# Gate and reciprocal-deviation broadcast moved from TensorE to DMA through DRAM, with uniform 97-token groups and a reordered step schedule

A Trainium2 kernel in raw Bass, reviewed for correctness before it was run.

## The reference

~~~python
import numpy as np
import jax
import jax.numpy as jnp
def _softmax(x, axis=-1):
    return jax.nn.softmax(x, axis=axis)
def _gelu(x):
    return jax.nn.gelu(x, approximate=True)
def _silu(x):
    return jax.nn.silu(x)
def _sigmoid(x):
    return jax.nn.sigmoid(x)
def _layernorm(x, axis=-1, eps=1e-05):
    m = jnp.mean(x, axis=axis, keepdims=True)
    v = jnp.var(x, axis=axis, keepdims=True)
    return (x - m) / jnp.sqrt(v + eps)
def _scatter_add(tgt, idx, src, axis=0):
    return tgt.at[idx].add(src)
def _segment_sum(src, seg, n):
    return jax.ops.segment_sum(src, seg, n)
kernel_name = 'mk_early_fusion_d1_tok_img512_r4_6033d2'
def setup_inputs(seed: int=0):
    np.random.seed(seed)
    _w = jnp.asarray
    def _rec_inputs():
        import jax
        import jax.numpy as jnp
        _rk = jax.random.key(seed)
        x = -0.000147625 + 0.999875 * jax.random.normal(jax.random.fold_in(_rk, 1), (64, 3, 224, 224), jnp.float32)
        txt = 0.00355565 + 0.408319 * jax.random.normal(jax.random.fold_in(_rk, 2), (64, 128, 128), jnp.float32)
        return (x, txt)
    x, txt = _rec_inputs()
    def _L0_tok_setup():
        import jax, jax.numpy as jnp
        import numpy as np
        N_PATCHES = 8
        PATCH = 28
        C = 3
        IN_D = C * PATCH * PATCH
        HID = 128
        SEQ = N_PATCHES * N_PATCHES + 1
        def _positional_embedding(seq_len, dim):
            i = np.arange(seq_len)[:, None].astype(np.float32)
            j = np.arange(dim)[None, :].astype(np.float32)
            ang = i / np.power(100000.0, j / dim)
            pe = np.where(j % 2 == 0, np.sin(ang), np.cos(ang))
            return jnp.asarray(pe, dtype=jnp.float32)
        key = jax.random.key(seed)
        k1, k2, k3, k4 = jax.random.split(key, 4)
        B = 64
        X = jax.random.normal(k1, (B, C, 224, 224), dtype=jnp.float32)
        bound = 1.0 / np.sqrt(IN_D)
        W = jax.random.uniform(k2, (HID, IN_D), minval=-bound, maxval=bound, dtype=jnp.float32)
        b = jax.random.uniform(k3, (HID,), minval=-bound, maxval=bound, dtype=jnp.float32)
        class_token = jax.random.uniform(k4, (1, HID), dtype=jnp.float32)
        pos_embed = _positional_embedding(SEQ, HID)
        return {'X': X, 'W': W, 'b': b, 'class_token': class_token, 'pos_embed': pos_embed}
    _L0_tok_all = _L0_tok_setup()
    _L0_tok_in = {k: v for k, v in _L0_tok_all.items() if k in ('W', 'b', 'class_token', 'pos_embed')}
    del _L0_tok_all
    def _L0_attn_setup():
        import jax, jax.numpy as jnp
        import numpy as np
        NUM_HEADS = 8
        NUM_GROUPS = 32
        EPS = 0.0001
        def group_norm(x, scale, bias):
            b, l, c = x.shape
            xg = x.reshape(b, l, NUM_GROUPS, c // NUM_GROUPS)
            mean = jnp.mean(xg, axis=(1, 3), keepdims=True)
            var = jnp.var(xg, axis=(1, 3), keepdims=True)
            xg = (xg - mean) * jax.lax.rsqrt(var + EPS)
            return xg.reshape(b, l, c) * scale + bias
        key = jax.random.key(seed)
        ks = jax.random.split(key, 6)
        bs, L, C = (4, 256, 128)
        hf = C // NUM_HEADS
        x = jax.random.normal(ks[0], (bs, L, C), dtype=jnp.float32)
        W_qkv = jax.random.normal(ks[1], (C, C * 2), dtype=jnp.float32) * (1.0 / C)
        gn_qkv_scale = jnp.ones((C * 2,), dtype=jnp.float32)
        gn_qkv_bias = jnp.zeros((C * 2,), dtype=jnp.float32)
        rel_emb = jax.random.normal(ks[2], (hf * 2, 2 * L - 1), dtype=jnp.float32) * (1.0 / hf)
        gn_out_scale = jnp.ones((C,), dtype=jnp.float32)
        gn_out_bias = jnp.zeros((C,), dtype=jnp.float32)
        return {'x': x, 'W_qkv': W_qkv, 'gn_qkv_scale': gn_qkv_scale, 'gn_qkv_bias': gn_qkv_bias, 'rel_emb': rel_emb, 'gn_out_scale': gn_out_scale, 'gn_out_bias': gn_out_bias}
    _L0_attn_all = _L0_attn_setup()
    _L0_attn_in = {k: v for k, v in _L0_attn_all.items() if k in ('W_qkv', 'gn_qkv_scale', 'gn_qkv_bias', 'rel_emb', 'gn_out_scale', 'gn_out_bias')}
    del _L0_attn_all
    def _L0_ffn_setup():
        import jax, jax.numpy as jnp
        import numpy as np
        K = 2
        key = jax.random.key(seed)
        ks = jax.random.split(key, 6)
        B, T, d, E, dff = (2, 512, 128, 8, 512)
        x = jax.random.normal(ks[0], (B, T, d), dtype=jnp.float32)
        Wg = jax.random.normal(ks[1], (d, E), dtype=jnp.float32) * 0.02
        W1 = jax.random.normal(ks[2], (E, d, dff), dtype=jnp.float32) * 0.02
        b1 = jnp.zeros((E, dff), dtype=jnp.float32)
        W2 = jax.random.normal(ks[3], (E, dff, d), dtype=jnp.float32) * 0.02
        b2 = jnp.zeros((E, d), dtype=jnp.float32)
        return {'x': x, 'Wg': Wg, 'W1': W1, 'b1': b1, 'W2': W2, 'b2': b2}
    _L0_ffn_all = _L0_ffn_setup()
    _L0_ffn_in = {k: v for k, v in _L0_ffn_all.items() if k in ('Wg', 'W1', 'b1', 'W2', 'b2')}
    del _L0_ffn_all
    return {'x': x, 'txt': txt, 'L0_tok_W': _L0_tok_in['W'], 'L0_tok_b': _L0_tok_in['b'], 'L0_tok_class_token': _L0_tok_in['class_token'], 'L0_tok_pos_embed': _L0_tok_in['pos_embed'], 'L0_attn_W_qkv': _L0_attn_in['W_qkv'], 'L0_attn_gn_qkv_scale': _L0_attn_in['gn_qkv_scale'], 'L0_attn_gn_qkv_bias': _L0_attn_in['gn_qkv_bias'], 'L0_attn_rel_emb': _L0_attn_in['rel_emb'], 'L0_attn_gn_out_scale': _L0_attn_in['gn_out_scale'], 'L0_attn_gn_out_bias': _L0_attn_in['gn_out_bias'], 'L0_ffn_Wg': _L0_ffn_in['Wg'], 'L0_ffn_W1': _L0_ffn_in['W1'], 'L0_ffn_b1': _L0_ffn_in['b1'], 'L0_ffn_W2': _L0_ffn_in['W2'], 'L0_ffn_b2': _L0_ffn_in['b2']}
def reference(x, txt, L0_tok_W, L0_tok_b, L0_tok_class_token, L0_tok_pos_embed, L0_attn_W_qkv, L0_attn_gn_qkv_scale, L0_attn_gn_qkv_bias, L0_attn_rel_emb, L0_attn_gn_out_scale, L0_attn_gn_out_bias, L0_ffn_Wg, L0_ffn_W1, L0_ffn_b1, L0_ffn_W2, L0_ffn_b2):
    import jax
    import jax.numpy as jnp
    def _L0_tok_ref(X, W, b, class_token, pos_embed):
        import jax, jax.numpy as jnp
        import numpy as np
        N_PATCHES = 8
        PATCH = 28
        C = 3
        IN_D = C * PATCH * PATCH
        HID = 128
        SEQ = N_PATCHES * N_PATCHES + 1
        def _positional_embedding(seq_len, dim):
            i = np.arange(seq_len)[:, None].astype(np.float32)
            j = np.arange(dim)[None, :].astype(np.float32)
            ang = i / np.power(100000.0, j / dim)
            pe = np.where(j % 2 == 0, np.sin(ang), np.cos(ang))
            return jnp.asarray(pe, dtype=jnp.float32)
        B = X.shape[0]
        patches = X.reshape(B, C, N_PATCHES, PATCH, N_PATCHES, PATCH)
        patches = patches.transpose(0, 2, 4, 1, 3, 5).reshape(B, N_PATCHES * N_PATCHES, IN_D)
        tokens = jnp.einsum('bpi,hi->bph', patches, W) + b
        cls = jnp.broadcast_to(class_token[None, :, :], (B, 1, HID))
        tokens = jnp.concatenate([cls, tokens], axis=1)
        return tokens * pos_embed[None, :, :]
    def _L0_attn_ref(x, W_qkv, gn_qkv_scale, gn_qkv_bias, rel_emb, gn_out_scale, gn_out_bias):
        import jax, jax.numpy as jnp
        import numpy as np
        NUM_HEADS = 8
        NUM_GROUPS = 32
        EPS = 0.0001
        def group_norm(x, scale, bias):
            b, l, c = x.shape
            xg = x.reshape(b, l, NUM_GROUPS, c // NUM_GROUPS)
            mean = jnp.mean(xg, axis=(1, 3), keepdims=True)
            var = jnp.var(xg, axis=(1, 3), keepdims=True)
            xg = (xg - mean) * jax.lax.rsqrt(var + EPS)
            return xg.reshape(b, l, c) * scale + bias
        bs, L, C = x.shape
        hf = C // NUM_HEADS
        qkv = x @ W_qkv
        qkv = group_norm(qkv, gn_qkv_scale, gn_qkv_bias)
        qkv = qkv.reshape(bs, L, NUM_HEADS, hf * 2).transpose((0, 2, 3, 1))
        q = qkv[:, :, :hf // 2]
        k = qkv[:, :, hf // 2:hf]
        v = qkv[:, :, hf:]
        rel_idx = jnp.arange(L)[:, None] - jnp.arange(L)[None, :] + (L - 1)
        rpe = rel_emb[:, rel_idx]
        rpe_q = rpe[:hf // 2]
        rpe_k = rpe[hf // 2:hf]
        rpe_v = rpe[hf:]
        logits = jnp.einsum('bhdi,bhdj->bhij', q, k) + jnp.einsum('bhdi,dij->bhij', q, rpe_k) + jnp.einsum('bhdi,dij->bhij', k, rpe_q)
        attn = jax.nn.softmax(logits, axis=3).astype(jnp.float32)
        wv = jnp.einsum('bhij,bhdj->bhdi', attn, v)
        wve = jnp.einsum('bhij,dij->bhdi', attn, rpe_v)
        out = (wv + wve).transpose((0, 3, 1, 2)).reshape(bs, L, C)
        return group_norm(out, gn_out_scale, gn_out_bias)
    def _L0_ffn_ref(x, Wg, W1, b1, W2, b2):
        import jax, jax.numpy as jnp
        import numpy as np
        K = 2
        logits = jnp.einsum('btd,de->bte', x, Wg)
        probs = jax.nn.softmax(logits, axis=-1)
        top_p, _top_i = jax.lax.top_k(probs, K)
        top_p = top_p / jnp.sum(top_p, axis=-1, keepdims=True)
        b2_sum = jnp.sum(b2, axis=0)
        out = jnp.zeros_like(x)
        for i in range(K):
            w_in = x * top_p[..., i:i + 1]
            h = jax.nn.gelu(jnp.einsum('btd,edf->ebtf', w_in, W1) + b1[:, None, None, :], approximate=False)
            out = out + jnp.einsum('ebtf,efd->btd', h, W2) + b2_sum
        return out
    h = _L0_tok_ref(x, L0_tok_W, L0_tok_b, L0_tok_class_token, L0_tok_pos_embed)
    h = jnp.concatenate([h, txt], axis=1)
    h = h + _L0_attn_ref(_layernorm(h, axis=-1), L0_attn_W_qkv, L0_attn_gn_qkv_scale, L0_attn_gn_qkv_bias, L0_attn_rel_emb, L0_attn_gn_out_scale, L0_attn_gn_out_bias)
    h = h + _L0_ffn_ref(_layernorm(h, axis=-1), L0_ffn_Wg, L0_ffn_W1, L0_ffn_b1, L0_ffn_W2, L0_ffn_b2)
    return h
_drawn_inputs = setup_inputs
def setup_inputs(seed=0):
    import zlib
    import numpy as np
    out = dict(_drawn_inputs(seed))
    spreads = {'L0_attn_gn_qkv_scale': (1.0, 0.2),
     'L0_attn_gn_qkv_bias': (0.0, 0.1),
     'L0_attn_gn_out_scale': (1.0, 0.2),
     'L0_attn_gn_out_bias': (0.0, 0.1),
     'L0_ffn_b1': (0.0, 0.1),
     'L0_ffn_b2': (0.0, 0.1)}
    factors = {}
    for name, (base, spread) in spreads.items():
        noise = np.random.default_rng([zlib.crc32(name.encode()), seed]).standard_normal(out[name].shape)
        drawn = base * np.exp(spread * noise) if base else spread * noise
        out[name] = jnp.asarray(drawn.astype(out[name].dtype))
    for name, factor in factors.items():
        out[name] = (out[name] * factor).astype(out[name].dtype)
    return out
~~~

## The kernel before

This version passed the check below.

Parts that the change does not touch are left out, as marked.

~~~python
from contextlib import ExitStack
import concourse.bass as bass
from concourse import mybir
F32 = mybir.dt.float32
F32R = mybir.dt.float32r
BF16 = mybir.dt.bfloat16
ACT = mybir.ActivationFunctionType
ALU = mybir.AluOpType
AX = mybir.AxisListType.X
P = 128
B, C_IN, IMG = 64, 3, 224
NP_, PATCH = 8, 28
NPATCH = NP_ * NP_
ROWS = C_IN * PATCH
TXT = 128
L = 1 + NPATCH + TXT
PAIRS = B // 2
T2 = 2 * L
H, HD, DK = 8, 16, 8
BH = 2 * H
OCT = 25
LP = 8 * OCT
RW = 2 * L - 1
GRP = 4
NG = (OCT + GRP - 1) // GRP
JC = [(0, 128), (128, L - 128)]
E, FF = 8, 512
NF = E * FF // P
RING = 8
LAG = 4
SUM_LAG = 2
GT = [(0, 97), (97, 97), (194, 96), (290, 96)]
GO = [0, 97, L, L + 96]
GW = 97
LN_EPS, GN_EPS = 1e-5, 1e-4
NB0 = 4
NT0 = B // NB0
QS0 = PATCH // 4
CO = {}
_at = 0
for _n, _w in (("ident", P), ("ones", P), ("cen", P), ("g8", P), ("g4", P), ("head", 2 * P), ("mask_bh", BH), ("mask_r", 8), ("mask_q", 8), ("place", HD + HD + HD)):
    CO[_n] = (_at, _w)
    _at += _w
NCONST = _at
EARLY = "txt mean1 var1 bc1 proj gmean gvar gaff nqk nv".split()
OUTPUT = "w2t ot otr ocopy".split()
SCHEDULE = (
    "c c vt qs0 am0 qs1 c c qs2 log0 am1 hkeep log1 qs3 log2 am2 txt log3 log4 log5 log6 am3 log7 log8 log9 log10 mean1 log11 log12 c qs4 var1 tr0 c c tr1 inv rel0 tr2 rel1 tr3 bc1 rel2 tr4 rel3 tr5 rel4 tr6 rel5 rel6 proj c pv0 rec0 gmean pv1 rec1 gvar place0 place1 c omean gaff c ovar c c c c c nqk c c oaff c c onorm c oh2 c c mean2 c c nv var2 top c gate c c gate2 c c bcast w2t w2t xin w2t a w2t ot a a otr hres ocopy"
).split()
AHEAD = SCHEDULE.count("a")
assert SCHEDULE.count("c") + AHEAD == NF and SCHEDULE.count("w2t") == LAG and AHEAD <= LAG
FILLS = (OCT + 1) // 2
QS = (0, 5, 10, 15, 20, OCT)
AM = (0, 7, 13, 19, OCT)
LOGS = 4
def piece_of(cuts, i):
    o = min(2 * i + 1, OCT - 1)
    return sum(o >= c for c in cuts[1:])
def is_first(t):
    return isinstance(t, int) and t == 0
def resident(nc, ctx):
    sb = lambda n, s: ctx.enter_context(nc.sbuf_tensor(n, s, F32))
    return dict(
# ... lines 64 to 75 left out
        rv_in=ctx.enter_context(nc.semaphore("rv_in")),
        w2_in=ctx.enter_context(nc.semaphore("w2_in")),
        const_in=ctx.enter_context(nc.semaphore("const_in")))
N_CONST = 16 * (13 + 8)
def patch_embed(nc, a, tok_scratch, R):
    with ExitStack() as ctx:
        sb = lambda n, s, d=F32: ctx.enter_context(nc.sbuf_tensor(n, s, d))
        sem = lambda n: ctx.enter_context(nc.semaphore(n))
# ... lines 84 to 88 left out
        ps = [ctx.enter_context(nc.psum_tensor(f"tok_ps{i}", [P, 512], F32)) for i in range(2)]
# ... lines 90 to 94 left out
        HALF = PATCH // 2
        X_ALL = 16 * C_IN * NB0
        def load(sp, i, slot):
            for b in range(NB0):
                for c in range(C_IN):
                    src = a["x"][bass.ds(i * NB0 + b, 1), c, :, :].rearrange("b (y r) w -> r (b y) w", r=PATCH)
                    dst = xt[c * PATCH:(c + 1) * PATCH, slot, b * NP_ * IMG:(b + 1) * NP_ * IMG]
                    sp.dma_start(dst.rearrange("r (y w) -> r y w", w=IMG), src).then_inc(x_in[slot], 16)
        def steps(slot, s0, s1):
            return xt[:, slot, :].rearrange("p (n s) -> p s n", s=PATCH)[:, s0:s1, :]
# ... lines 105 to 122 left out
        def _(pe):
            pe.wait_ge(w_in, 16)
            with pe.Fori(0, NT0 // 2) as k:
                for slot in range(2):
                    pe.wait_ge(tok_copied, k * 2 + slot + 1)
                    for s in range(PATCH):
                        if s % QS0 == 0:
                            half, part = divmod(s // QS0, 2)
                            pe.wait_ge((act_packed, dve_packed)[half], k * 4 + 2 * slot + part + 1)
                        m = nc.tensor.matmul(ps[slot][:, 0:n], wt[:, s, :], xs[:, slot, s, :], start=(s == 0), stop=(s == PATCH - 1))
                    m.then_inc(x_used, 1)
        @block.scalar
        def _(act):
            vec = R["vec"]
            for dst, src in [(R["con"][:, :], a["consts"]), (R["wq_z"][:, :], a["wq"]), (R["wk_z"][:, :], a["wk"]),
# ... lines 138 to 140 left out
                             (R["b2_s"][:, :], a["b2"])]:
                act.dma_start(dst, src).then_inc(R["const_in"], 16)
            for r in range(8):
                c0 = 126 - r
                act.dma_start(R["rw"][r:P - 7 + r:8, :], a["rel_rev"][:, c0:c0 + RW]).then_inc(R["const_in"], 16)
            def pack(k, slot):
                act.wait_ge(x_used, k * 2 + slot + 1)
# ... lines 148 to 150 left out
            def copy_tokens(k, slot):
                act.wait_ge(x_used, k * 2 + slot + 3)
                act.wait_ge(tok_out[slot], k * 16 + 16)
                nc.scalar.activation(tok[:, slot, :], ps[slot][:, 0:n], ACT.Copy).then_inc(tok_copied, 1)
                act.wait_ge(tok_copied, k * 2 + slot + 3)
                act.dma_start(tok_scratch[:, bass.ds(k * (2 * NB0) + slot * NB0, NB0), :],
# ... lines 157 to 171 left out
            nc.vector.memset(xs[64:P, 0, :, :], 0.0).then_inc(zeroed, 1)
            dve.sem_inc(tok_copied, 2)
            dve.sem_inc(x_used, 2)
            dve.wait_ge(zeroed, 2)
            for slot in range(2):
                dve.sem_inc(tok_out[slot], 16)
            with dve.Fori(0, NT0 // 2) as k:
                for slot in range(2):
                    dve.wait_ge(x_used, k * 2 + slot + 1)
                    dve.wait_ge(x_in[slot], k * X_ALL + X_ALL)
                    for s in (HALF, HALF + QS0):
                        nc.vector.tensor_copy(xs[0:ROWS, slot, s:s + QS0, :], steps(slot, s, s + QS0)).then_inc(dve_packed, 1)
def fused_block(nc, txt, w1, tok_scratch, u_scratch, r_scratch, out, R):
    with ExitStack() as ctx:
        sb = lambda n, s, d=F32: ctx.enter_context(nc.sbuf_tensor(n, s, d))
        sem = lambda n: ctx.enter_context(nc.semaphore(n))
        con, wq_z, wk_z, wv_s, vec, pos_s, wg_s, b1_s, b2_s, rv, w2_s, rw = (
            R[n] for n in "con wq_z wk_z wv_s vec pos_s wg_s b1_s b2_s rv w2_s rw".split())
        K = {n: con[:, a:a + w] for n, (a, w) in CO.items()}
        ident, ones, g8, g4 = K["ident"], K["ones"], K["g8"], K["g4"]
        b2x2 = sb("b2x2", [P, 1])
        half = sb("half", [P, 3])
        w1_hi = sb("w1_hi", [P, NF * P], F32R)
        w1_lo = sb("w1_lo", [P, NF * P], F32R)
        tok = sb("tok2", [P, 2, NPATCH])
# ... lines 197 to 209 left out
        a_bd = sb("a_bd", [P, OCT, BH, 8])
        mx = sb("mx", [P, 32])
        sm = sb("sm", [P, 2, 32])
        inv = sb("inv", [P, OCT, 8])
        lp = sb("lp", [P, OCT, L])
        pr = [sb(f"probs{c}", [P, OCT, BH, 8]) for c in range(2)]
        v_pad = [sb(f"v_pad{b}", [P, 2, H, 32]) for b in range(2)]
        top8 = sb("top8", [P, 4, 8])
        dl = sb("dl", [P, 8])
        wait_slot = sb("wait_slot", [P, 4])
        ep = sb("ep", [P, 8])
        r_bc = sb("r_bc", [P, T2])
        rs1, rs2 = sb("rs1", [P, 4]), sb("rs2", [P, 4])
        x_hi = sb("x_hi", [P, T2], F32R)
        x_lo = sb("x_lo", [P, T2], F32R)
        ratio = sb("ratio", [P, T2])
        hres = sb("hres", [P, T2])
        gelu1 = sb("gelu1", [P, RING, T2])
        gelu2 = sb("gelu2", [P, RING, T2])
        o_s = sb("o_s", [P, 4, P])
        wm = lp[:, :, 0:P].rearrange("p o (b r) -> p o b r", r=8)
        w1_st = [x[:, :, :, :].rearrange("p a b c -> p (a b c)")[:, 0:4 * FF] for x in pr]
        bank = [ctx.enter_context(nc.psum_tensor(f"bank{i}", [P, 512], F32)) for i in range(8)]
        zb, yb, lg, pv, misc = bank[0:2], bank[2], bank[3:5], bank[5:7], bank[7]
        lt = bank[3:7]
        LN = {"1": (misc, e1, e2, rs1), "2": (pv[0], t1, t2, rs2)}
        names = """w1_in w1_hi_ready w1_split setup_dve setup_pool setup_act tok_in txt_t h_ready qk_ready v_ready
            bn mv_ready gmean gspread gvar gve grstd affine_part affine norm q_spread a_spread a_masked u_out r_out log_ready max_done log_done
            vt v_copied tr_ready tr0_copied tr1_copied wm_done pv_done pv_ready inv_part inv_ready rec_done o_part obn omv omean ospread ovar ove orstd oaff_part oaffine
            onorm h2_ready logits top_done dl_ready e_ready e1_ready gap_ready p1_part p1_ready bcast_ready
            xp_done ffn_in xh_done gtmp otmp rel_ready z_ready z2_done g_done hres_done h_kept hs_done w2_done ot_ready o_t os_ready out_done""".split()
        S = {n: sem(n) for n in names}
        for n in ("const_in", "rv_in", "w2_in"):
            S[n] = R[n]
        for k in ("1", "2"):
            for n in ("mean", "delta", "square", "var", "vareps", "rstd", "rstd_bc", "x"):
                S[n + k] = sem(n + k)
        GS, GB, OS, OB, BT, CL = vec[:, 0:4], vec[:, 4:8], vec[:, 8:9], vec[:, 9:10], vec[:, 10:11], vec[:, 11:12]
        V2 = lambda t: t[:, 0:T2]
        block = ctx.enter_context(nc.Block())
        def turn(attend, mlp, end, n, late, early):
            f, ahead, w = AHEAD, 0, NF - LAG
# ... lines 252 to 274 left out
            with eng.Fori(0, PAIRS - 2) as n:
                turn(attend, mlp, end, n, n + 1, n + 2)
            turn(attend, mlp, end, PAIRS - 2, PAIRS - 1, None)
            turn(attend, mlp, end, PAIRS - 1, None, None)
        def ring_wait(eng, sem_, f, n):
            eng.wait_ge(sem_, n * NF + f + 1)
        @block.sync
        def _(sp):
            def tokens(t, spread_free=lambda: None):
                sp.dma_start(tok[:, :, :], tok_scratch[:, bass.ds(t * 2, 2), :]).then_inc(S["tok_in"], 16)
                spread_free()
                sp.dma_start(txt_s[:, :, :], txt[bass.ds(t * 2, 2), :, :].rearrange("b t c -> t b c")).then_inc(S["tok_in"], 16)
            def repeat_rstd(t):
                sp.wait_ge(S["rstd1"], t + 1)
                for k, (a, b) in enumerate(zip(GO, GO[1:] + [T2])):
                    sp.dma_start(r_scratch[a:b].unsqueeze(1), rs1[0:b - a, k:k + 1]).then_inc(S["r_out"], 16)
                sp.wait_ge(S["r_out"], t * 64 + 64)
                sp.dma_start(r_bc[:, :], r_scratch[0:T2].unsqueeze(0).broadcast_to([P, T2])).then_inc(S["rstd_bc1"], 16)
            def spread(t):
                repeat_rstd(t)
                sp.wait_ge(S["norm"], t * 4 + 2)
                for src, x in enumerate((k_f, q_f)):
                    sp.dma_start(u_scratch[src, :, :, :].rearrange("d b i -> b d i"), x[:, :]).then_inc(S["u_out"], 16)
                sp.wait_ge(S["u_out"], t * 32 + 32)
                sp.dma_start(a_rep[:, :, :], u_scratch[:, :, :, :].rearrange("s d b i -> (s d) (b i)").unsqueeze(1)
                             .broadcast_to([2 * DK, 8, BH * LP])).then_inc(S["a_spread"], 16)
            def store(n):
                sp.wait_ge(S["os_ready"], n * 2 + 4)
                for k, (a, w) in enumerate(GT):
                    sp.dma_start(out[bass.ds(n * T2 + a, w), :], o_s[0:w, k, :]).then_inc(S["out_done"], 16)
            tokens(0)
            for piece in range(2):
                sp.dma_start(w1_st[piece].rearrange("d (e f) -> d e f", f=FF),
                             w1[4 * piece:4 * piece + 4, :, :].rearrange("e d f -> d e f")).then_inc(S["w1_in"], 16)
            for t in range(2):
                sp.wait_ge(S["h_ready"], t * 2 + 2)
                tokens(t + 1, lambda: sp.wait_ge(S["log_ready"], t * FILLS) if t else None)
                spread(t)
            with sp.Fori(0, PAIRS - 3) as n:
                sp.wait_ge(S["h_ready"], n * 2 + 6)
                tokens(n + 3, lambda: sp.wait_ge(S["log_ready"], n * FILLS + 2 * FILLS))
                spread(n + 2)
                store(n)
            sp.wait_ge(S["log_ready"], (PAIRS - 1) * FILLS)
            spread(PAIRS - 1)
            store(PAIRS - 3)
            store(PAIRS - 2)
            store(PAIRS - 1)
            sp.wait_ge(S["out_done"], 64 * PAIRS + 64)
        @block.tensor
        def _(pe):
            mm = nc.tensor.matmul
            def w2_step(f, n):
                if f == 0:
                    pe.wait_ge(S["os_ready"], n * 2 + 2)
                    pe.wait_ge(S["w2_in"], 16)
                pe.wait_ge(S["hs_done"], n * NF + f + 1 + RING)
                mm(yb[:, 0:T2], w2_s[:, f, :], gelu1[:, f % RING, :], start=(f == 0), stop=(f == NF - 1)).then_inc(S["w2_done"], 1)
            def mlp(f, n):
                if f == 0:
# ... lines 335 to 341 left out
                if f == 0:
                    pe.wait_ge(S["ffn_in"], n * 2 + 2)
                mm(z, w1_hi[:, w], x_lo[:, :], start=False, stop=True).then_inc(S["z_ready"], 1)
                if f >= LAG:
                    w2_step(f - LAG, n)
# ... lines 347 to 354 left out
            def mean_of(k, t):
                pe.wait_ge(S["h_ready" if k == "1" else "h2_ready"], t * 2 + 2)
                src = h[:, :, :].rearrange("p b l -> p (b l)") if k == "1" else h2[:, :]
                mm(LN[k][0][:, 0:T2], ones if k == "1" else K["cen"], src, start=True, stop=True).then_inc(S["mean" + k], 1)
            def var_of(k, t):
                ps, _, sq, _ = LN[k]
                pe.wait_ge(S["square" + k], t + 1)
                for i, a in enumerate(GO):
                    m = mm(ps[0:GW, i:i + 1], sq[:, a:a + GW], ones[:, 0:1], start=True, stop=True)
                m.then_inc(S["var" + k], 1)
                if k == "2":
                    for i, a in enumerate(GO):
                        m = mm(pv[1][0:GW, 8 * i:8 * i + 8], t1[:, a:a + GW], wg_s[:, :], start=True, stop=True)
                    m.then_inc(S["logits"], 1)
            def broadcast(ps, cols):
                for i, a in enumerate(GO):
                    m = mm(ps[:, a:a + GW], cols[0:GW, i:i + 1].broadcast_to([GW, P]), ident[0:GW, 0:GW],
                           start=True, stop=True)
                return m
            def transpose_v(t):
                pe.wait_ge(S["norm"], t * 4 + 4)
                for b in range(2):
                    for c, (j0, jn) in enumerate(JC):
                        i = nc.tensor.transpose(misc[0:jn, (2 * b + c) * P:(2 * b + c + 1) * P],
                                                e2[:, b * L + j0:b * L + j0 + jn], ident)
                i.then_inc(S["vt"], 1)
            def attend(s, t):
                if s == "txt":
                    pe.wait_ge(S["tok_in"], t * 32 + 32)
                    if not is_first(t):
                        pe.wait_ge(S["v_copied"], t * 4)
# ... lines 386 to 392 left out
                elif s == "proj":
# ... lines 394 to 398 left out
                    i.then_inc(S["qk_ready"], 1)
                    mm(lg[0][:, 0:T2], wv_s[:, :], V2(e2), start=True, stop=True).then_inc(S["v_ready"], 1)
                elif s == "gmean":
                    pe.wait_ge(S["mv_ready"], t * 4 + 4)
                    mm(lg[1][:, 0:4], g8, mv[:, :, 0], start=True, stop=True).then_inc(S["gmean"], 1)
                elif s == "gvar":
                    pe.wait_ge(S["gspread"], t + 1)
                    mm(lg[1][:, 0:4], g8, gst[:, 3, :], start=True, stop=True).then_inc(S["gvar"], 1)
                elif s == "vt":
                    transpose_v(t)
                elif s[:3] == "log":
                    i = int(s[3:])
                    if i == 0 or piece_of(QS, i) > piece_of(QS, i - 1):
                        pe.wait_ge(S["q_spread"], t * (len(QS) - 1) + piece_of(QS, i) + 1)
                    if i == 0 or piece_of(AM, i) > piece_of(AM, i - 1):
                        pe.wait_ge(S["a_masked"], t * (len(AM) - 1) + piece_of(AM, i) + 1)
                    if i >= LOGS:
                        pe.wait_ge(S["log_done"], t * FILLS + i - LOGS + 1)
                    for k in range(2 if 2 * i + 1 < OCT else 1):
                        o = 2 * i + k
                        dst = lt[(i + 2) % LOGS][:, k * 256:k * 256 + L]
                        mm(dst, q_bd[:, o, :, :], k_f[:, 0:L], start=True, stop=False)
                        m = mm(dst, a_bd[:, o, :, :], rw[:, 192 - 8 * o:192 - 8 * o + L], start=False, stop=True)
                    m.then_inc(S["log_ready"], 1)
                elif s[:2] == "tr":
                    g = int(s[2])
                    octs = range(g * GRP, min(OCT, (g + 1) * GRP))
                    for c, (j0, jn) in enumerate(JC):
                        if g == 0:
                            pe.wait_ge(S["log_done"], t * FILLS + FILLS - 2 + c)
                        else:
                            pe.wait_ge(S[f"tr{c}_copied"], t * NG + g)
# ... lines 431 to 449 left out
                elif s[:3] == "rel":
# ... lines 451 to 455 left out
                    if g == 0:
                        pe.wait_ge(S["log_done"], t * FILLS + FILLS)
                    elif g >= 2:
                        pe.wait_ge(S["wm_done"], t * NG + g - 1)
# ... lines 460 to 470 left out
                        for j in range(H // 2):
                            hh = 2 * j + e
                            m = mm(pv[b][32 * j:32 * j + 32, 0:LP], K["place"][:, 16 - 16 * e:48 - 16 * e],
                                   wm[:, :, H * b + hh, :], start=False, stop=(e == 1), skip_group_check=True,
                                   tile_position=(0, 32 * j))
                    m.then_inc(S["pv_ready"], 1)
                elif s == "omean":
                    pe.wait_ge(S["omv"], t * 2 + 2)
                    mm(pv[0][:, 0:2], g4, mv_o[:, :, 0], start=True, stop=True).then_inc(S["omean"], 1)
                elif s == "ovar":
                    pe.wait_ge(S["ospread"], t + 1)
                    mm(pv[0][:, 0:2], g4, gst_o[:, 3, 0:2], start=True, stop=True).then_inc(S["ovar"], 1)
                elif s == "bcast":
                    pe.wait_ge(S["p1_ready"], t + 1)
                    broadcast(pv[1], ep[:, 4:8])
                    broadcast(pv[0], ep[:, 0:4]).then_inc(S["bcast_ready"], 1)
            pe.wait_ge(S["const_in"], N_CONST)
            pe.wait_ge(S["setup_dve"], 7)
            turns(pe, attend, mlp, end, lambda: pe.wait_ge(S["w1_split"], 2))
        @block.vector
        def _(dve):
            v = nc.vector
            def carry_wait(k):
                v.memset(wait_slot[:, k:k + 1], 0.0)
            def mlp(f, n):
                dve.wait_ge(S["z_ready"], n * NF + f + 1)
                ring_wait(dve, S["hs_done"], f, n)
                v.tensor_tensor(gelu2[:, f % RING, :], zb[f % 2][:, 0:T2], ratio[:, :], ALU.mult).then_inc(S["z2_done"], 1)
            def end(s, n, _f):
                if s == "ot":
                    dve.wait_ge(S["w2_done"], n * NF + NF + RING)
                    dve.wait_ge(S["hres_done"], n + 1)
                    v.tensor_tensor(hres[:, :], yb[:, 0:T2], hres[:, :], ALU.add).then_inc(S["ot_ready"], 1)
                elif s == "ocopy":
                    dve.wait_ge(S["o_t"], n + 1)
                    dve.wait_ge(S["out_done"], n * 64 + 64)
                    v.tensor_copy(o_s[0:GW, 0:2, :], yb[0:GW, 0:2 * P].rearrange("p (k c) -> p k c", k=2)).then_inc(S["os_ready"], 1)
                    v.tensor_copy(o_s[0:96, 2:4, :], yb[0:96, 2 * P:4 * P].rearrange("p (k c) -> p k c", k=2)).then_inc(S["os_ready"], 1)
            def layernorm(s, k, t):
                src = h[:, :, :].rearrange("p b l -> p (b l)") if k == "1" else h2[:, :]
                ps, delta, sq, rs = LN[k]
                if s == "mean":
                    dve.wait_ge(S["mean" + k], t + 1)
                    if k == "1":
                        v.tensor_tensor(V2(delta), src, ps[:, 0:T2], ALU.subtract).then_inc(S["delta" + k], 1)
                    else:
                        v.tensor_copy(V2(delta), ps[:, 0:T2]).then_inc(S["delta" + k], 1)
                    dve.wait_ge(S["delta" + k], t + 1)
                    v.tensor_tensor(V2(sq), V2(delta), V2(delta), ALU.mult).then_inc(S["square" + k], 1)
                elif s == "var":
                    dve.wait_ge(S["var" + k], t + 1)
                    v.tensor_scalar(rs[0:GW, 0:4], ps[0:GW, 0:4], LN_EPS, None, ALU.add).then_inc(S["vareps" + k], 1)
                else:
                    dve.wait_ge(S["rstd_bc" + k], t * 16 + 16)
                    v.tensor_tensor(V2(sq), V2(delta), r_bc[:, :], ALU.mult).then_inc(S["x" + k], 1)
            def group_spread(m, stats, gs, psum, ready, tmp, done, t):
                gm, dm, d2, spread = (gs[:, i, 0:m] for i in range(4))
                dve.wait_ge(ready, t + 1)
                v.tensor_copy(gm, psum)
                v.tensor_tensor(dm, stats[:, 0:m, 0], psum, ALU.subtract).then_inc(tmp, 1)
                dve.wait_ge(tmp, t * 2 + 1)
                v.tensor_tensor(d2, dm, dm, ALU.mult).then_inc(tmp, 1)
                dve.wait_ge(tmp, t * 2 + 2)
                v.tensor_tensor(spread, d2, stats[:, 0:m, 1], ALU.add).then_inc(done, 1)
            def group_affine(m, gs, rstd, part, done, scale, bias, t):
                gm, _, d2, _, rs, sc, bi = (gs[:, i, 0:m] for i in range(7))
                dve.wait_ge(rstd, t + 1)
                v.tensor_tensor(sc, scale, rs, ALU.mult).then_inc(part, 1)
                dve.wait_ge(part, t * 2 + 1)
                v.tensor_tensor(d2, gm, sc, ALU.mult).then_inc(part, 1)
                dve.wait_ge(part, t * 2 + 2)
                v.tensor_tensor(bi, bias, d2, ALU.subtract).then_inc(done, 1)
            def inverse_out(b, t):
                dve.wait_ge(S["pv_done"], t * 2 + b + 1)
                v.tensor_copy(t2[:, b * LP:b * LP + L], pv[b][:, 256:256 + L]).then_inc(S["rec_done"], 1)
            def attend(s, t):
# ... lines 547 to 599 left out
                elif s == "inv":
                    dve.wait_ge(S["log_done"], t * FILLS + FILLS)
                    v.reciprocal(sm[:, 1, 0:OCT], sm[:, 0, 0:OCT]).then_inc(S["inv_part"], 1)
                    dve.wait_ge(S["inv_part"], t + 1)
                    v.tensor_tensor(inv[:, :, :], sm[:, 1, 0:OCT].unsqueeze(2).broadcast_to([P, OCT, 8]),
                                    K["mask_q"].unsqueeze(1).broadcast_to([P, OCT, 8]), ALU.mult).then_inc(S["inv_ready"], 1)
                elif s in ("rec0", "rec1"):
                    inverse_out(int(s[3]), t)
                elif s[:3] == "rel":
# ... lines 609 to 611 left out
                    v.tensor_tensor(wm[:, g * GRP:g * GRP + w, :, :],
                                    pv[g % 2][:, 0:w * P].rearrange("p (o b r) -> p o b r", o=w, r=8),
                                    K["mask_r"].unsqueeze(1).unsqueeze(1).broadcast_to([P, w, BH, 8]),
                                    ALU.mult).then_inc(S["wm_done"], 1)
                elif s in ("place0", "place1"):
                    b = int(s[5])
                    bs = slice(b * LP, b * LP + L)
                    dve.wait_ge(S["pv_ready"], t * 2 + b + 1)
                    dve.wait_ge(S["rec_done"], t * 2 + b + 1)
                    v.tensor_tensor(t1[:, bs], pv[b][:, 0:L], t2[:, bs], ALU.mult).then_inc(S["o_part"], 1)
                    dve.wait_ge(S["o_part"], t * 2 + b + 1)
                    v.bn_stats(st_o[:, b, :], t1[:, bs]).then_inc(S["obn"], 1)
                    dve.wait_ge(S["obn"], t * 2 + b + 1)
                    carry_wait(1 + b)
# ... lines 626 to 628 left out
                elif s == "ovar":
                    dve.wait_ge(S["ovar"], t + 1)
                    v.tensor_scalar(gst_o[:, 4, 0:2], pv[0][:, 0:2], GN_EPS, None, ALU.add).then_inc(S["ove"], 1)
                elif s == "oaff":
                    group_affine(2, gst_o, S["orstd"], S["oaff_part"], S["oaffine"],
                                 OS.broadcast_to([P, 2]), OB.broadcast_to([P, 2]), t)
                elif s == "oh2":
                    for b in range(2):
                        dve.wait_ge(S["onorm"], t * 2 + b + 1)
                        bs = slice(b * L, (b + 1) * L)
                        v.tensor_tensor(h2[:, bs], h2[:, bs], t2[:, b * LP:b * LP + L], ALU.add).then_inc(S["h2_ready"], 1)
                elif s == "top":
                    dve.wait_ge(S["logits"], t + 1)
                    carry_wait(3)
                    for k in range(4):
                        v.max(top8[0:GW, k, :], pv[1][0:GW, 8 * k:8 * k + 8]).then_inc(S["top_done"], 1)
                    dve.wait_ge(S["top_done"], t * 4 + 4)
                    v.tensor_tensor(dl[0:GW, 0:4], top8[0:GW, :, 1], top8[0:GW, :, 0], ALU.subtract).then_inc(S["gap_ready"], 1)
                elif s == "gate":
                    dve.wait_ge(S["gap_ready"], t + 1)
                    dve.wait_ge(S["rstd2"], t + 1)
                    v.tensor_tensor(dl[0:GW, 0:4], dl[0:GW, 0:4], rs2[0:GW, 0:4], ALU.mult).then_inc(S["dl_ready"], 1)
                elif s == "gate2":
                    dve.wait_ge(S["e_ready"], t + 1)
                    v.tensor_tensor(dl[0:GW, 4:8], ep[0:GW, 0:4], half[0:GW, 2:3].broadcast_to([GW, 4]), ALU.add).then_inc(S["e1_ready"], 1)
                    dve.wait_ge(S["e1_ready"], t + 1)
                    v.reciprocal(ep[0:GW, 4:8], dl[0:GW, 4:8]).then_inc(S["p1_part"], 1)
                    dve.wait_ge(S["p1_part"], t + 1)
                    v.tensor_tensor(ep[0:GW, 4:8], ep[0:GW, 4:8], rs2[0:GW, 0:4], ALU.mult).then_inc(S["p1_ready"], 1)
                elif s == "bcast":
                    dve.wait_ge(S["bcast_ready"], t + 1)
                    v.tensor_tensor(V2(t2), V2(t1), pv[1][:, 0:T2], ALU.mult).then_inc(S["xp_done"], 1)
                elif s == "xin":
                    if not is_first(t):
                        dve.wait_ge(S["z2_done"], t * NF)
                    v.tensor_copy(ratio[:, :], pv[0][:, 0:T2]).then_inc(S["ffn_in"], 1)
                    dve.wait_ge(S["xh_done"], t + 1)
                    v.tensor_tensor(x_lo[:, :], V2(t2), x_hi[:, :].bitcast(F32), ALU.subtract).then_inc(S["ffn_in"], 1)
                elif s == "hres":
                    if not is_first(t):
                        dve.wait_ge(S["o_t"], t)
                    v.tensor_tensor(hres[:, :], h2[:, :], b2x2[:, :].broadcast_to([P, T2]), ALU.add).then_inc(S["hres_done"], 1)
            z = S["setup_dve"]
            v.memset(q_f[:, :], 0.0); v.memset(k_f[:, :], 0.0).then_inc(z, 2)
            v.memset(half[:, 0:1], -0.5).then_inc(z, 1)
            v.memset(half[:, 2:3], 1.0)
            v.memset(half[:, 1:2], 2.718281828459045).then_inc(z, 1)
            v.memset(v_pad[0][:, :, :, :], 0.0); v.memset(v_pad[1][:, :, :, :], 0.0).then_inc(z, 1)
            dve.wait_ge(S["const_in"], N_CONST)
            for b in range(2):
                v.tensor_tensor(h[:, b, 0:1], CL, pos_s[:, 0:1], ALU.mult)
            v.tensor_reduce(b2x2[:, :], b2_s[:, :], AX, ALU.add).then_inc(z, 1)
            dve.wait_ge(z, 6)
            v.tensor_scalar(b2x2[:, :], b2x2[:, :], 2.0, None, ALU.mult).then_inc(z, 1)
            dve.sem_inc(S["out_done"], 64)
            dve.sem_inc(S["os_ready"], 2)
            dve.sem_inc(S["hs_done"], RING)
            dve.sem_inc(S["w2_done"], RING)
            def split_w1():
# ... lines 688 to 693 left out
        def _(act):
            a = nc.scalar.activation
            def mlp(f, n):
                act.wait_ge(S["z2_done"], n * NF + f + 1)
                ring_wait(act, S["w2_done"], f, n)
                a(gelu1[:, f % RING, :], zb[f % 2][:, 0:T2], ACT.Gelu, bias=b1_s[:, f:f + 1]).then_inc(S["g_done"], 1)
                a(gelu2[:, f % RING, :], gelu2[:, f % RING, :], ACT.Gelu, bias=b1_s[:, f:f + 1]).then_inc(S["g_done"], 1)
            def copy_v(t):
                act.wait_ge(S["vt"], t + 1)
                if not is_first(t):
                    act.wait_ge(S["pv_done"], t * 2)
# ... lines 705 to 710 left out
            def attend(s, t):
                sc, bi = gst[:, 5, :], gst[:, 6, :]
                if s == "nqk":
                    act.wait_ge(S["affine"], t + 1)
                    for k, dst in enumerate((q_f, k_f)):
                        a(dst[:, 0:L], misc[:, 256 * k:256 * k + L], ACT.Identity,
                          bias=bi[:, k:k + 1], scale=sc[:, k:k + 1]).then_inc(S["norm"], 1)
                elif s == "nv":
                    for b in range(2):
                        a(e2[:, b * L:(b + 1) * L], lg[0][:, b * L:(b + 1) * L], ACT.Identity,
                          bias=bi[:, 2 + b:3 + b], scale=sc[:, 2 + b:3 + b]).then_inc(S["norm"], 1)
                elif s == "vt":
                    copy_v(t)
# ... lines 724 to 727 left out
                elif s[:3] == "log":
                    i = int(s[3:])
                    w = 2 if 2 * i + 1 < OCT else 1
                    if i == 0 and not is_first(t):
                        act.wait_ge(S["pv_ready"], t * 2)
                    act.wait_ge(S["max_done"], t * FILLS + i + 1)
                    for k in range(w):
                        o = 2 * i + k
# ... lines 736 to 744 left out
                elif s == "onorm":
                    act.wait_ge(S["oaffine"], t + 1)
                    for b in range(2):
                        bs = slice(b * LP, b * LP + L)
                        a(t2[:, bs], t1[:, bs], ACT.Identity, bias=gst_o[:, 6, b:b + 1], scale=gst_o[:, 5, b:b + 1]).then_inc(S["onorm"], 1)
                elif s == "xin":
                    act.wait_ge(S["xp_done"], t + 1)
                    a(x_hi[:, :], V2(t2), ACT.Copy).then_inc(S["xh_done"], 1)
            act.wait_ge(S["setup_dve"], 5)
            act.wait_ge(S["const_in"], N_CONST)
# ... lines 755 to 759 left out
        def _(pool):
# ... lines 761 to 767 left out
            def end(s, n, f):
                if s == "w2t" and f >= NF - SUM_LAG:
                    gelu_sum(f, n)
            def rsqrt(x, ready, done, t):
                pool.wait_ge(ready, t + 1)
                g.tensor_tensor(x, x, half[0:x.shape[0], 0:1].broadcast_to(list(x.shape)), ALU.pow).then_inc(done, 1)
            def attend(s, t):
                if s in ("var1", "var2"):
# ... lines 776 to 780 left out
                elif s[:2] == "qs":
                    o0, o1 = QS[int(s[2]):int(s[2]) + 2]
                    if s == "qs0":
                        pool.wait_ge(S["norm"], t * 4 + 2)
                        if not is_first(t):
                            pool.wait_ge(S["log_ready"], t * FILLS)
                    g.tensor_tensor(q_bd[:, o0:o1, :, :],
                                    q_f[:, 8 * o0:8 * o1].rearrange("p (o r) -> p o r", r=8).unsqueeze(2).broadcast_to([P, o1 - o0, BH, 8]),
                                    K["mask_bh"].unsqueeze(1).unsqueeze(3).broadcast_to([P, o1 - o0, BH, 8]), ALU.mult).then_inc(S["q_spread"], 1)
                elif s == "gate":
                    pool.wait_ge(S["dl_ready"], t + 1)
                    g.tensor_tensor(ep[0:GW, 0:4], half[0:GW, 1:2].broadcast_to([GW, 4]), dl[0:GW, 0:4], ALU.pow).then_inc(S["e_ready"], 1)
            pool.wait_ge(S["setup_dve"], 5)
            pool.wait_ge(S["const_in"], N_CONST)
            turns(pool, attend, mlp, end)
def build(nc, a, out):
    tok_scratch = nc.dram_tensor("tok_scratch", (P, B, NPATCH), F32, kind="Internal").ap()
    u_scratch = nc.dram_tensor("u_scratch", (2, DK, BH, LP), F32, kind="Internal").ap()
    r_scratch = nc.dram_tensor("r_scratch", (T2 + 2,), F32, kind="Internal").ap()
    with ExitStack() as ctx:
        R = resident(nc, ctx)
        patch_embed(nc, a, tok_scratch, R)
        fused_block(nc, a["txt"], a["w1"], tok_scratch, u_scratch, r_scratch, out.rearrange("b l c -> (b l) c"), R)
def shape_constants(np):
    c = np.zeros((P, NCONST), np.float32)
    p = np.arange(P)
    def put(name, value):
        a, w = CO[name]
        c[:, a:a + w] = value
    put("ident", np.eye(P))
    put("ones", 1.0 / P)
    put("head", (p[:, None, None] // 8 == 8 * np.arange(2)[None, :, None] + p[None, None] // HD).reshape(P, -1))
    put("cen", np.eye(P) - 1.0 / P)
    put("g8", (p[:, None] // 8 == p[None] // 8) / 8.0)
    put("g4", (p[:, None] // 4 == p[None] // 4) / 4.0)
# ... lines 816 to 822 left out
def kernel(**inputs):
# ... lines 824 to 848 left out
    aps = {k[3:]: nc.dram_tensor(k, v.shape, mybir.dt.from_np(v.dtype), kind="ExternalInput").ap() for k, v in arrays.items()}
    out = nc.dram_tensor("out", (B, L, P), F32, kind="ExternalOutput").ap()
# ... lines 851 to 853 left out
~~~

## The change

The change takes the per-token gate broadcast off TensorE and PSUM. The `ep` columns are written to rows of `g_scratch`, and DMA repeats each row over 128 partitions into `g_bc`, as was already done for the first layer norm's reciprocal deviation. Token groups become four equal runs of `GW` = 97, so one `columns_out` helper serves all three rows, and the two padding columns past `T2` are cleared at setup. The schedule is reordered so that spreads, `bc1` and `nv` overlap the MLP steps better.

~~~diff
--- before.py
+++ after.py
@@ -29,10 +29,10 @@
 RING = 8
 LAG = 4
 SUM_LAG = 2
 GT = [(0, 97), (97, 97), (194, 96), (290, 96)]
-GO = [0, 97, L, L + 96]
 GW = 97
+GO = [0, GW, 2 * GW, 3 * GW]
 LN_EPS, GN_EPS = 1e-5, 1e-4
 NB0 = 4
 NT0 = B // NB0
 QS0 = PATCH // 4
@@ -44,9 +44,9 @@
 NCONST = _at
 EARLY = "txt mean1 var1 bc1 proj gmean gvar gaff nqk nv".split()
 OUTPUT = "w2t ot otr ocopy".split()
 SCHEDULE = (
-    "c c vt qs0 am0 qs1 c c qs2 log0 am1 hkeep log1 qs3 log2 am2 txt log3 log4 log5 log6 am3 log7 log8 log9 log10 mean1 log11 log12 c qs4 var1 tr0 c c tr1 inv rel0 tr2 rel1 tr3 bc1 rel2 tr4 rel3 tr5 rel4 tr6 rel5 rel6 proj c pv0 rec0 gmean pv1 rec1 gvar place0 place1 c omean gaff c ovar c c c c c nqk c c oaff c c onorm c oh2 c c mean2 c c nv var2 top c gate c c gate2 c c bcast w2t w2t xin w2t a w2t ot a a otr hres ocopy"
+    "c c am0 vt hkeep qs0 qs1 c qs2 c qs3 log0 am1 qs4 log1 log2 txt am2 log3 log4 am3 log5 log6 log7 log8 log9 log10 mean1 log11 var1 log12 tr0 c bc1 inv tr1 rel0 c tr2 rel1 tr3 rel2 tr4 rel3 tr5 rel4 tr6 rel5 rel6 c proj pv0 gmean rec0 pv1 rec1 gvar place0 c place1 c omean c gaff ovar c c c c c nqk c c oaff c c onorm c oh2 c c mean2 c c var2 top c gate c c gate2 nv c c bcast w2t w2t xin w2t a w2t ot a a otr hres ocopy"
 ).split()
 AHEAD = SCHEDULE.count("a")
 assert SCHEDULE.count("c") + AHEAD == NF and SCHEDULE.count("w2t") == LAG and AHEAD <= LAG
 FILLS = (OCT + 1) // 2
@@ -180,9 +180,9 @@
                     dve.wait_ge(x_used, k * 2 + slot + 1)
                     dve.wait_ge(x_in[slot], k * X_ALL + X_ALL)
                     for s in (HALF, HALF + QS0):
                         nc.vector.tensor_copy(xs[0:ROWS, slot, s:s + QS0, :], steps(slot, s, s + QS0)).then_inc(dve_packed, 1)
-def fused_block(nc, txt, w1, tok_scratch, u_scratch, r_scratch, out, R):
+def fused_block(nc, txt, w1, tok_scratch, u_scratch, g_scratch, out, R):
     with ExitStack() as ctx:
         sb = lambda n, s, d=F32: ctx.enter_context(nc.sbuf_tensor(n, s, d))
         sem = lambda n: ctx.enter_context(nc.semaphore(n))
         con, wq_z, wk_z, wv_s, vec, pos_s, wg_s, b1_s, b2_s, rv, w2_s, rw = (
@@ -218,8 +218,9 @@
         dl = sb("dl", [P, 8])
         wait_slot = sb("wait_slot", [P, 4])
         ep = sb("ep", [P, 8])
         r_bc = sb("r_bc", [P, T2])
+        g_bc = sb("g_bc", [P, 2, T2])
         rs1, rs2 = sb("rs1", [P, 4]), sb("rs2", [P, 4])
         x_hi = sb("x_hi", [P, T2], F32R)
         x_lo = sb("x_lo", [P, T2], F32R)
         ratio = sb("ratio", [P, T2])
@@ -233,11 +234,11 @@
         zb, yb, lg, pv, misc = bank[0:2], bank[2], bank[3:5], bank[5:7], bank[7]
         lt = bank[3:7]
         LN = {"1": (misc, e1, e2, rs1), "2": (pv[0], t1, t2, rs2)}
         names = """w1_in w1_hi_ready w1_split setup_dve setup_pool setup_act tok_in txt_t h_ready qk_ready v_ready
-            bn mv_ready gmean gspread gvar gve grstd affine_part affine norm q_spread a_spread a_masked u_out r_out log_ready max_done log_done
+            bn mv_ready gmean gspread gvar gve grstd affine_part affine norm q_spread a_spread a_masked u_out log_ready max_done log_done
             vt v_copied tr_ready tr0_copied tr1_copied wm_done pv_done pv_ready inv_part inv_ready rec_done o_part obn omv omean ospread ovar ove orstd oaff_part oaffine
-            onorm h2_ready logits top_done dl_ready e_ready e1_ready gap_ready p1_part p1_ready bcast_ready
+            onorm h2_ready logits top_done dl_ready e_ready e1_ready gap_ready p1_part p1_ready r_out e_out p1_out p1_bc e_bc
             xp_done ffn_in xh_done gtmp otmp rel_ready z_ready z2_done g_done hres_done h_kept hs_done w2_done ot_ready o_t os_ready out_done""".split()
         S = {n: sem(n) for n in names}
         for n in ("const_in", "rv_in", "w2_in"):
             S[n] = R[n]
@@ -283,14 +284,29 @@
             def tokens(t, spread_free=lambda: None):
                 sp.dma_start(tok[:, :, :], tok_scratch[:, bass.ds(t * 2, 2), :]).then_inc(S["tok_in"], 16)
                 spread_free()
                 sp.dma_start(txt_s[:, :, :], txt[bass.ds(t * 2, 2), :, :].rearrange("b t c -> t b c")).then_inc(S["tok_in"], 16)
+            def columns_out(row, cols, c0, done):
+                for k in range(4):
+                    sp.dma_start(row[k * GW:k * GW + GW].unsqueeze(1), cols[0:GW, c0 + k:c0 + k + 1]).then_inc(done, 16)
+            def repeat(dst, row, done):
+                sp.dma_start(dst, row[0:T2].unsqueeze(0).broadcast_to([P, T2])).then_inc(done, 16)
             def repeat_rstd(t):
                 sp.wait_ge(S["rstd1"], t + 1)
-                for k, (a, b) in enumerate(zip(GO, GO[1:] + [T2])):
-                    sp.dma_start(r_scratch[a:b].unsqueeze(1), rs1[0:b - a, k:k + 1]).then_inc(S["r_out"], 16)
+                columns_out(g_scratch[2, :], rs1, 0, S["r_out"])
                 sp.wait_ge(S["r_out"], t * 64 + 64)
-                sp.dma_start(r_bc[:, :], r_scratch[0:T2].unsqueeze(0).broadcast_to([P, T2])).then_inc(S["rstd_bc1"], 16)
+                repeat(r_bc[:, :], g_scratch[2, :], S["rstd_bc1"])
+            def repeat_gates(t):
+                sp.wait_ge(S["e_ready"], t + 1)
+                columns_out(g_scratch[0, :], ep, 0, S["e_out"])
+                sp.wait_ge(S["p1_ready"], t + 1)
+                columns_out(g_scratch[1, :], ep, 4, S["p1_out"])
+                if not is_first(t):
+                    sp.wait_ge(S["ffn_in"], t * 2)
+                sp.wait_ge(S["p1_out"], t * 64 + 64)
+                repeat(g_bc[:, 1, :], g_scratch[1, :], S["p1_bc"])
+                sp.wait_ge(S["e_out"], t * 64 + 64)
+                repeat(g_bc[:, 0, :], g_scratch[0, :], S["e_bc"])
             def spread(t):
                 repeat_rstd(t)
                 sp.wait_ge(S["norm"], t * 4 + 2)
                 for src, x in enumerate((k_f, q_f)):
@@ -309,16 +325,20 @@
             for t in range(2):
                 sp.wait_ge(S["h_ready"], t * 2 + 2)
                 tokens(t + 1, lambda: sp.wait_ge(S["log_ready"], t * FILLS) if t else None)
                 spread(t)
+            repeat_gates(0)
             with sp.Fori(0, PAIRS - 3) as n:
                 sp.wait_ge(S["h_ready"], n * 2 + 6)
                 tokens(n + 3, lambda: sp.wait_ge(S["log_ready"], n * FILLS + 2 * FILLS))
                 spread(n + 2)
+                repeat_gates(n + 1)
                 store(n)
             sp.wait_ge(S["log_ready"], (PAIRS - 1) * FILLS)
             spread(PAIRS - 1)
+            repeat_gates(PAIRS - 2)
             store(PAIRS - 3)
+            repeat_gates(PAIRS - 1)
             store(PAIRS - 2)
             store(PAIRS - 1)
             sp.wait_ge(S["out_done"], 64 * PAIRS + 64)
         @block.tensor
@@ -365,13 +385,8 @@
                 if k == "2":
                     for i, a in enumerate(GO):
                         m = mm(pv[1][0:GW, 8 * i:8 * i + 8], t1[:, a:a + GW], wg_s[:, :], start=True, stop=True)
                     m.then_inc(S["logits"], 1)
-            def broadcast(ps, cols):
-                for i, a in enumerate(GO):
-                    m = mm(ps[:, a:a + GW], cols[0:GW, i:i + 1].broadcast_to([GW, P]), ident[0:GW, 0:GW],
-                           start=True, stop=True)
-                return m
             def transpose_v(t):
                 pe.wait_ge(S["norm"], t * 4 + 4)
                 for b in range(2):
                     for c, (j0, jn) in enumerate(JC):
@@ -479,12 +494,8 @@
                     mm(pv[0][:, 0:2], g4, mv_o[:, :, 0], start=True, stop=True).then_inc(S["omean"], 1)
                 elif s == "ovar":
                     pe.wait_ge(S["ospread"], t + 1)
                     mm(pv[0][:, 0:2], g4, gst_o[:, 3, 0:2], start=True, stop=True).then_inc(S["ovar"], 1)
-                elif s == "bcast":
-                    pe.wait_ge(S["p1_ready"], t + 1)
-                    broadcast(pv[1], ep[:, 4:8])
-                    broadcast(pv[0], ep[:, 0:4]).then_inc(S["bcast_ready"], 1)
             pe.wait_ge(S["const_in"], N_CONST)
             pe.wait_ge(S["setup_dve"], 7)
             turns(pe, attend, mlp, end, lambda: pe.wait_ge(S["w1_split"], 2))
         @block.vector
@@ -655,14 +666,15 @@
                     v.reciprocal(ep[0:GW, 4:8], dl[0:GW, 4:8]).then_inc(S["p1_part"], 1)
                     dve.wait_ge(S["p1_part"], t + 1)
                     v.tensor_tensor(ep[0:GW, 4:8], ep[0:GW, 4:8], rs2[0:GW, 0:4], ALU.mult).then_inc(S["p1_ready"], 1)
                 elif s == "bcast":
-                    dve.wait_ge(S["bcast_ready"], t + 1)
-                    v.tensor_tensor(V2(t2), V2(t1), pv[1][:, 0:T2], ALU.mult).then_inc(S["xp_done"], 1)
+                    dve.wait_ge(S["p1_bc"], t * 16 + 16)
+                    v.tensor_tensor(V2(t2), V2(t1), g_bc[:, 1, :], ALU.mult).then_inc(S["xp_done"], 1)
                 elif s == "xin":
                     if not is_first(t):
                         dve.wait_ge(S["z2_done"], t * NF)
-                    v.tensor_copy(ratio[:, :], pv[0][:, 0:T2]).then_inc(S["ffn_in"], 1)
+                    dve.wait_ge(S["e_bc"], t * 16 + 16)
+                    v.tensor_tensor(ratio[:, :], g_bc[:, 0, :], half[:, 2:3].broadcast_to([P, T2]), ALU.mult).then_inc(S["ffn_in"], 1)
                     dve.wait_ge(S["xh_done"], t + 1)
                     v.tensor_tensor(x_lo[:, :], V2(t2), x_hi[:, :].bitcast(F32), ALU.subtract).then_inc(S["ffn_in"], 1)
                 elif s == "hres":
                     if not is_first(t):
@@ -671,8 +683,10 @@
             z = S["setup_dve"]
             v.memset(q_f[:, :], 0.0); v.memset(k_f[:, :], 0.0).then_inc(z, 2)
             v.memset(half[:, 0:1], -0.5).then_inc(z, 1)
             v.memset(half[:, 2:3], 1.0)
+            for x in (e1, e2, t1, t2):
+                v.memset(x[:, T2:], 0.0)
             v.memset(half[:, 1:2], 2.718281828459045).then_inc(z, 1)
             v.memset(v_pad[0][:, :, :, :], 0.0); v.memset(v_pad[1][:, :, :, :], 0.0).then_inc(z, 1)
             dve.wait_ge(S["const_in"], N_CONST)
             for b in range(2):
@@ -795,13 +809,13 @@
             turns(pool, attend, mlp, end)
 def build(nc, a, out):
     tok_scratch = nc.dram_tensor("tok_scratch", (P, B, NPATCH), F32, kind="Internal").ap()
     u_scratch = nc.dram_tensor("u_scratch", (2, DK, BH, LP), F32, kind="Internal").ap()
-    r_scratch = nc.dram_tensor("r_scratch", (T2 + 2,), F32, kind="Internal").ap()
+    g_scratch = nc.dram_tensor("g_scratch", (3, 4 * GW), F32, kind="Internal").ap()
     with ExitStack() as ctx:
         R = resident(nc, ctx)
         patch_embed(nc, a, tok_scratch, R)
-        fused_block(nc, a["txt"], a["w1"], tok_scratch, u_scratch, r_scratch, out.rearrange("b l c -> (b l) c"), R)
+        fused_block(nc, a["txt"], a["w1"], tok_scratch, u_scratch, g_scratch, out.rearrange("b l c -> (b l) c"), R)
 def shape_constants(np):
     c = np.zeros((P, NCONST), np.float32)
     p = np.arange(P)
     def put(name, value):
~~~

## The check

The check is the build for the chip, then a run in the instruction-level simulator with its race detector on. The run must end, and the outputs must be finite and agree with the reference within bounds. The ways it can end:

A. it passes
B. a data race: two accesses to the same memory (SBUF, PSUM or DRAM) that nothing orders, a PSUM bank conflict among them
C. a semaphore race: a wait that different increments can meet, or an increment or clear that is not ordered with a wait and can change what the wait sees
D. deadlock or hang: instructions wait on each other for ever, whether the build finds the cycle, the simulator stops, or the run times out
E. NaN or inf turns up in an output or on the way
F. wrong values: finite, but they differ from the reference by more than the check allows
G. a read of memory that was never written or still holds another tile's data, or an access out of bounds
H. the build refuses the kernel: no space, an operand or instruction that the hardware rules do not allow, or a check of the builder such as low-precision accumulation
I. the chip stops the program with an error

## The review, before the run

**Group geometry, the riskiest part.** `L` = 193 and `T2` = 386. The old `GO` = [0, 97, 193, 289] ended exactly at 386. The new `GO` = [0, 97, 194, 291] ends at 388, so the last group reads columns 386 and 387, which hold no token. The change covers this with `v.memset(x[:, T2:], 0.0)` on `e1, e2, t1, t2`, once at setup.

- Layer norm 1 squares into `e2`. The visible writers of `e2` (`V2(sq)` and `nv`, up to `2*L`) stop at 386. The pad stays 0, the variance is 0 + 1e-5, and its root is finite.
- Layer norm 2 squares into `t2`, whose attention layout has pitch `LP` = 200. `rec1` and `onorm` write `t2[:, b * LP:b * LP + L]`, which is 200:393 for b = 1. That destroys the pad on every trip. `V2(sq)` then rewrites only 0:386.
- At `var2`, columns 386 and 387 of `t2` are therefore `onorm` outputs of image 1, positions 186 and 187. They are signed values, neither squares nor zeros.

`mm(ps[0:GW, i:i+1], sq[:, a:a + GW], ones[:, 0:1])` puts their channel means in rows 95 and 96 of column 3. A group-norm output averaged over 128 channels has either sign, with magnitude near 0.1. Adding `LN_EPS` = 1e-5 does not make it positive. There are 64 such values over 32 pairs, so negative ones are practically certain.

GpSimd then raises `rs2` to -0.5 with `ALU.pow`, and a negative base gives NaN. The NaN passes through `gate` into `dl` and `ep`, and on to `g_scratch[0..1, 386:388]`. `repeat` reads only `row[0:T2]`, so no output token sees it. A check of intermediate results would stop on this NaN. `t1`'s pad is also stale at `logits`, but finite.

**DRAM rows and `g_bc`.** SP waits on all 64 counts of `p1_out` and `e_out` before each repeat. Row reuse at t+1 is behind `e_ready`/`p1_ready` of t+1, which the new writes of `ep` raise. Those follow DVE's `xin(t)`, which waited on `e_bc(t)`. `g_bc` reuse is behind `sp.wait_ge(S["ffn_in"], t * 2)`, at two increments per trip. Safe.

**Row 2 and `r_bc`.** SP waits for `norm` of t before the next trip, and that depends on the read of `r_bc`. Safe.

**SP order.** Spreads cover 0..31. Gates are 0, then 1..29 in the loop, then 30 and 31. Stores are 0..28, then 29, 30 and 31. In each turn SP's waits follow `txt`, the logs, `nqk`, `gate`, `gate2`, `ocopy`. `bc1` comes after `log12`, which SP awaits first. No cycle found.

**Schedule count.** 29 `c` plus 3 `a` is 32 = `NF`, and there are four `w2t`. The assert holds.

**PSUM.** With `bcast` gone from TensorE, the next writers of `pv` are `log0` and `log1`. They wait for `a_masked`, which (taking the masking to be on DVE) follows DVE's reads of the previous turn. Late `nv` reads bank 3, and `vt` waits for `norm` at `t * 4 + 4` before `log2` rewrites it. Safe.

**Setup memsets.** They precede later increments of `setup_dve` on the same engine, and TensorE waits for 7. Safe.

**Moved steps with hidden code.** `hkeep` now precedes `log0`. If it relied on `max_done` to follow the previous `hres`, the order on `h2` now has to come from another wait, such as ACT's `z2_done` waits in the `c` steps before it. An explicit wait is likely but not shown.

**Space and values.** `g_bc` adds 3088 bytes per partition. The row index `97*k + r` equals the token index, and `ratio` is still `e`, so real tokens keep their values.

**Least trusted place:** the `t2` tail at `var2`, read as a sum of squares.

A 0.22, B 0.08, C 0.02, D 0.04, E 0.57, F 0.02, G 0.03, H 0.02, I 0.00

Forecast: E

## The result

The version produced NaN or inf.

~~~text
NonfiniteError: rs2 has 1 nan elements, 0.25773195876288657%
~~~

## The repair

A later version passed the same check. Against the failing version:

~~~diff
--- before.py
+++ after.py
@@ -521,19 +521,19 @@
                 src = h[:, :, :].rearrange("p b l -> p (b l)") if k == "1" else h2[:, :]
                 ps, delta, sq, rs = LN[k]
                 if s == "mean":
                     dve.wait_ge(S["mean" + k], t + 1)
                     if k == "1":
                         v.tensor_tensor(V2(delta), src, ps[:, 0:T2], ALU.subtract).then_inc(S["delta" + k], 1)
                     else:
                         v.tensor_copy(V2(delta), ps[:, 0:T2]).then_inc(S["delta" + k], 1)
                     dve.wait_ge(S["delta" + k], t + 1)
-                    v.tensor_tensor(V2(sq), V2(delta), V2(delta), ALU.mult).then_inc(S["square" + k], 1)
+                    v.tensor_tensor(sq[:, 0:4 * GW], delta[:, 0:4 * GW], delta[:, 0:4 * GW], ALU.mult).then_inc(S["square" + k], 1)
                 elif s == "var":
                     dve.wait_ge(S["var" + k], t + 1)
                     v.tensor_scalar(rs[0:GW, 0:4], ps[0:GW, 0:4], LN_EPS, None, ALU.add).then_inc(S["vareps" + k], 1)
                 else:
                     dve.wait_ge(S["rstd_bc" + k], t * 16 + 16)
                     v.tensor_tensor(V2(sq), V2(delta), r_bc[:, :], ALU.mult).then_inc(S["x" + k], 1)
             def group_spread(m, stats, gs, psum, ready, tmp, done, t):
                 gm, dm, d2, spread = (gs[:, i, 0:m] for i in range(4))
                 dve.wait_ge(ready, t + 1)
~~~

## Why

**The fault.** The new `GO = [0, GW, 2 * GW, 3 * GW]` is [0, 97, 194, 291], so the four groups cover 388 columns while `T2` is 386. Columns 386 and 387 hold no token. They land in column 3 of the statistics, rows 95 and 96, since 291 + 95 = 386 and 291 + 96 = 387.

The change tries to keep these columns at zero with one setup loop, `v.memset(x[:, T2:], 0.0)` over `e1, e2, t1, t2`. For the second layer norm, `t2` is the buffer of squares, and it is also attention scratch with image pitch `LP` = 200. Within a pair the order is as follows.

1. `rec1` writes `t2[:, b * LP:b * LP + L]`, which is 200:393 for b = 1, so the zeros at 386 and 387 are gone.
2. `onorm` writes the same range with normalised attention outputs. Columns 386 and 387 become positions 186 and 187 of image 1, with either sign.
3. At `mean2`, `V2(sq)` writes the squares to 0:386 only.
4. At `var2`, `mm(ps[0:GW, i:i + 1], sq[:, a:a + GW], ones[:, 0:1], ...)` averages column 3 over 291:388. For the two extra rows the result is a mean of signed values over 128 channels.
5. `LN_EPS` adds 1e-5, and the GpSimd helper `rsqrt` raises the result to -0.5. A negative base gives NaN.

**The message.** It names `rs2` with 1 NaN element, 0.2577 %. `rs2[0:GW, 0:4]` has 97 × 4 = 388 elements, and 1/388 is 0.2577 %. All other entries are means of squares plus 1e-5 and cannot be negative, so the NaN must be in row 95 or 96 of column 3. One of the two sums was below -1e-5 and the other was not.

**The repair.** One line changes: the square now runs over `0:4 * GW`, so it writes `t2[:, 386:388]` on every trip before `var2` reads it. Its input there is `t1`, whose columns 386 and 387 still hold the attention output that `place1` left in `t1[:, 200:393]`. That value belongs to no token of the layer norm, but it is finite, and its square is not negative. The sum plus 1e-5 is positive, so the root is finite.

This cures the NaN at its source. The two padding results remain meaningless numbers, which is harmless because `repeat` reads only `row[0:T2]`. The earlier contents of `t2` are no longer needed by then. `oh2` has read them on the same engine, and `mean2` waits for `h2_ready`.

For the first layer norm, by the lines shown, the same line squares the cleared pad of `e1`, so the pad of `e2` stays zero as before. The setup memset of `t1` and `t2` has no part in the cure, because attention overwrites columns 386 and 387 of both in every pair.

The schedule, `g_scratch`, `g_bc`, `repeat_gates` and the semaphores are untouched by the repair. The later version passed with them, so none of them is a fault that this check finds on its own.

**Not settled.** The message does not say which of the two rows held the NaN or in which loop trip. The lines that call `rsqrt` for `var2` are left out, so the step from `vareps2` to the root in `rs2` rests on the helper, the `LN` table and the wait of `gate` on `rstd2`.

## On a chip

By the code shown, the outputs would not be harmed: the bad entry travels through `dl` and `ep` only in its own row and column to `g_scratch[..., 386:388]`, and `repeat` reads `row[0:T2]`. So it is the checker that objects, to a value no output token uses. What the engine returns for a negative base with exponent -0.5 on a chip is not shown.

## The review in hindsight

The review named the cause and the letter. The step that decided it was comparing the extent of each writer of `t2` with the new read extent: "`rec1` and `onorm` write `t2[:, b * LP:b * LP + L]`, which is 200:393 for b = 1. That destroys the pad on every trip." From there it followed the two columns to rows 95 and 96 of column 3, to the `pow`, and to the point where `repeat` drops them. It also saw that an output comparison alone would not notice, while a check of intermediates would. The message fits this to the element count.

The magnitude "near 0.1" was an estimate that the run neither confirms nor denies; only the sign and a size above 1e-5 mattered. The doubt about `hkeep` and `h2` is closed, as far as this check reaches, by the later version, which passed with the same schedule.

## What to carry to other kernels

When a tile is rounded up to equal groups, list every writer of the padding in each buffer that is read at the new width, including other uses of that buffer with a different pitch. A memset at setup holds only until the first such writer; for padding in reused scratch, check what each trip leaves there before the read and whether the steps after the read can stand that value. Then follow the padding through any root, power or reciprocal: a value that no output uses can still stop a check that looks at intermediates.
